# A change to a kernel

A Trainium2 kernel in Tile for eight cores. Each change is traced through the code before it is run; then its result is given, and at the end why.

## The inputs

From the reference program:

~~~python
kernel_name = 'mk_xattn_ffn_d1_seqx_r4_6f6e0c'
~~~

The reference program's inputs, by name, type and shape, before any split over the cores:

~~~text
x: bfloat16 [8, 512, 512]
ctx_512: bfloat16 [8, 1601, 128]
L0_xattn_Wq: bfloat16 [512, 512]
L0_xattn_Wkv_expand: bfloat16 [1024, 128]
L0_xattn_Wout: bfloat16 [512, 512]
L0_ffn_router_w: bfloat16 [4096, 512]
L0_ffn_router_b: bfloat16 [4096]
L0_ffn_expert_w: bfloat16 [8, 512, 512]
L0_ffn_expert_b: bfloat16 [8, 512]
~~~

## The kernel

This version passes the check below.

~~~python
import concourse.bass as bass
from concourse import mybir
from concourse.masks import make_identity
BF = mybir.dt.bfloat16
F32 = mybir.dt.float32
ACT = mybir.ActivationFunctionType
ALU = mybir.AluOpType
PSUM = bass.MemoryType.PSUM
P = 128
EPS = 1e-5
SCALE = 32.0 ** -0.5
GROUP = [list(range(8))]
WARM = 6
LB = 6
XB = (0.0, 0.0)
class Plan:
    def __init__(self):
        self.ops, self.last_w, self.readers = [], {}, {}
    def op(self, eng, dur, fn, r=(), w=(), bias=0.0, lat=0.17):
        i = len(self.ops)
        deps = set()
        for k in r:
            if k in self.last_w:
                deps.add(self.last_w[k])
            self.readers.setdefault(k, []).append(i)
        for k in w:
            if k in self.last_w:
                deps.add(self.last_w[k])
            deps.update(self.readers.pop(k, ()))
            self.last_w[k] = i
        deps.discard(i)
        tiles = []
        for k in list(r) + list(w):
            b = k[0] if isinstance(k, tuple) else k
            if isinstance(b, Slot) and b not in tiles:
                tiles.append(b)
                b.left += 1
        self.ops.append((eng, dur, fn, deps, tiles, bias, lat))
    def schedule(self):
        ops = self.ops
        n = len(ops)
        succ = [[] for _ in range(n)]
        need = [0] * n
        for i, o in enumerate(ops):
            need[i] = len(o[3])
            for d in o[3]:
                succ[d].append(i)
        rank = [0.0] * n
        for i in range(n - 1, -1, -1):
            t = max((rank[j] for j in succ[i]), default=0.0)
            rank[i] = t + ops[i][1] + ops[i][6]
        prio = [rank[i] + ops[i][5] for i in range(n)]
        ready = [0.0] * n
        free = {}
        avail = {}
        for i in range(n):
            if need[i] == 0:
                avail.setdefault(ops[i][0], []).append(i)
        order, start = [], [0.0] * n
        seq = {}
        left = {}
        endt = {}
        count = 0
        while count < n:
            best = None
            for e, lst in avail.items():
                f = free.get(e, 0.0)
                cand = []
                for i in lst:
                    t = max(f, ready[i])
                    ok = True
                    for b in ops[i][4]:
                        if b not in seq_no(self):
                            q = seq.setdefault(b.tag, [])
                            if len(q) >= b.bufs:
                                old = q[len(q) - b.bufs]
                                if left.get(old, old.left) > 0:
                                    ok = False
                                    break
                                t = max(t, endt[old] + 0.17)
                    if ok:
                        cand.append((t, i))
                if not cand:
                    continue
                t0 = min(c[0] for c in cand)
                pick = max((c for c in cand if c[0] <= t0 + 0.02), key=lambda c: (prio[c[1]], -c[1]))
                if best is None or pick[0] < best[0]:
                    best = (pick[0], pick[1], e)
            if best is None:
                for e, lst in avail.items():
                    for i in lst:
                        print(e, [(b.args[3], b.tag, b in seq_no(self), [(x.args[3], left.get(x, x.left)) for x in seq[b.tag]][-3:]) for b in ops[i][4]])
            t, i, e = best
            eng, dur, fn, deps, tiles, bias, lat = ops[i]
            start[i] = t
            free[e] = t + dur
            for b in tiles:
                if b not in seq_no(self):
                    seq_no(self).add(b)
                    seq[b.tag].append(b)
                left[b] = left.get(b, b.left) - 1
                endt[b] = max(endt.get(b, 0.0), t + dur + lat)
            avail[e].remove(i)
            for j in succ[i]:
                need[j] -= 1
                same = ops[j][0] == e
                ready[j] = max(ready[j], t + dur + ((0.06 if same and e != "PE" else 0.0) if same else lat))
                if need[j] == 0:
                    avail.setdefault(ops[j][0], []).append(j)
            order.append(i)
            count += 1
        order.sort(key=lambda i: (start[i], i))
        self.start = start
        self.order = order
        return max(start[i] + ops[i][1] for i in range(n))
def seq_no(plan):
    if not hasattr(plan, "_placed"):
        plan._placed = set()
    return plan._placed
class Slot:
    def __init__(self, pool, shape, dtype, name, tag, bufs=1):
        self.args = (pool, shape, dtype, name, tag, bufs)
        self.tag, self.bufs, self.left, self.tile = tag, bufs, 0, None
    def __getitem__(self, k):
        return self.get()[k]
    def get(self):
        if self.tile is None:
            pool, shape, dtype, name, tag, bufs = self.args
            self.tile = pool.tile(shape, dtype, name=name, tag=tag, bufs=bufs)
        return self.tile
def input_shard_spec():
    eight = ("core_a", "core_b", "hbm")
    return {"x": (eight, None, None), "ctx_512": (eight, None, None)}
def kernel(tc, ins, outs):
    nc = tc.nc
    out = outs[0]
    x, ctx = ins["x"], ins["ctx_512"]
    wq, wkv, wout = ins["L0_xattn_Wq"], ins["L0_xattn_Wkv_expand"], ins["L0_xattn_Wout"]
    rw, rb = ins["L0_ffn_router_w"], ins["L0_ffn_router_b"]
    ew, eb = ins["L0_ffn_expert_w"], ins["L0_ffn_expert_b"]
    ewf = ew.rearrange("e o h -> (e o) h")
    E = mybir.EngineType
    pl = Plan()
    op = pl.op
    with (
        tc.tile_pool(name="const", bufs=1) as cp,
        tc.tile_pool(name="work", bufs=1) as wp,
        tc.tile_pool(name="psum", bufs=1, space=PSUM) as pp,
        tc.manual_schedule(engines={E.PE, E.Activation, E.DVE, E.Pool, E.SP}),
    ):
        V, G, A, T = nc.vector, nc.gpsimd, nc.scalar, nc.tensor
        SY = nc.sync
        def load(dur, fn, w):
            op("DMA", dur, fn, w=w, lat=2.0)
        x_sb = cp.tile([P, 4, 512], BF, name="x_sb")
        wqT = Slot(cp, [P, 4, 512], BF, "wqT", "k0")
        ctxT = cp.tile([P, 1, 512], BF, name="ctxT")
        wkvT = cp.tile([P, 1, 1024], BF, name="wkvT")
        woutT = cp.tile([P, 4, 512], BF, name="woutT")
        rb_bf = cp.tile([P, 4, 8], BF, name="rb_bf")
        rw_all = cp.tile([P, 4, 4, 1024], BF, name="rw_all", tag="big32")
        eb_sb = cp.tile([P, 512], BF, name="eb_sb")
        ewT = [cp.tile([P, 4, 1024], BF, name=f"ewT{c}") for c in range(4)]
        op("DMA", 2.5, lambda: None, w=["dma0"], lat=0.0)
        for t in range(2):
            load(0.4, lambda t=t: A.dma_start(out=x_sb[:, t], in_=x[0, t * P:(t + 1) * P, :]), [("x", t)])
        load(0.45, lambda: SY.dma_start_transpose(out=ctxT[:], in_=ctx[0, 0:512, :]), ["ctxT"])
        load(1.8, lambda: SY.dma_start_transpose(out=wqT[:], in_=wq[:, :]), [(wqT, 0)])
        load(0.9, lambda: SY.dma_start_transpose(out=wkvT[:], in_=wkv[:, :]), ["wkvT"])
        load(0.8, lambda: A.dma_start(out=x_sb[:, 2:4], in_=x[0, 2 * P:4 * P, :].rearrange("(t p) h -> p t h", p=P)),
             [("x", 2), ("x", 3)])
        load(0.25, lambda: A.dma_start(out=rb_bf[:], in_=rb.rearrange("(c p e) -> p c e", c=4, p=P)), ["rb_bf"])
        load(1.8, lambda: SY.dma_start_transpose(out=woutT[:], in_=wout[:, :]), ["woutT"])
        for c in range(4):
            load(3.86, lambda c=c: SY.dma_start_transpose(out=rw_all[:, c], in_=rw[c * 1024:(c + 1) * 1024, :]), [("rw", c)])
        op("Pool", 0.45, lambda: G.memset(eb_sb[:], 0.0), w=["eb"], bias=500)
        def ld_eb():
            for g in range(2):
                SY.dma_start(out=eb_sb[:].rearrange("(j r) o -> j r o", r=32)[:, g, :], in_=eb[4 * g:4 * g + 4, :])
        op("DMA", 0.1, ld_eb, r=[("rw", 3)], w=["eb"], lat=2.0)
        for c in range(4):
            load(3.86, lambda c=c: SY.dma_start_transpose(out=ewT[c][:], in_=ewf[c * 1024:(c + 1) * 1024, :]), [("ew", c)])
        ident = cp.tile([P, P], BF, name="ident")
        op("Pool", 0.6, lambda: make_identity(nc, ident[:]), w=["ident"], bias=400)
        mhalf = cp.tile([P, 2], F32, name="mhalf")
        op("Pool", 0.03, lambda: G.memset(mhalf[:], -0.5), w=["mhalf"], bias=300)
        v = cp.tile([P, 4, 16, 33], BF, name="v")
        op("Pool", 0.28, lambda: G.memset(v[:, :, :, 32:33], 1.0), w=["vones"])
        onecol = [cp.tile([P, 32], BF, name=f"onecol{g}") for g in range(2)]
        for g in range(2):
            op("Pool", 0.06, lambda g=g: (G.memset(onecol[g][:], 0.0), G.memset(onecol[g][:, g:g + 1], 0.5)), w=["onecol"])
        rbias = cp.tile([P, 4, 8], F32, name="rbias")
        op("Pool", 0.15, lambda: G.tensor_copy(out=rbias[:], in_=rb_bf[:]), r=["rb_bf"], w=["rbias"])
        sel = cp.tile([P, 8, P], BF, name="sel")
        def mk_sel():
            G.memset(sel[:], 0.0)
            for e in range(8):
                r = 32 * (e % 4) + e // 4
                G.affine_select(out=sel[:, e], in_=sel[:, e], pattern=[[0, P]], compare_op=ALU.not_equal,
                                fill=1.0, base=-r, channel_multiplier=1)
        op("Pool", 2.8, mk_sel, w=["sel"], bias=-1000)
        warm = cp.tile([P, 512], BF, name="warm")
        op("DVE", 0.27, lambda: V.memset(warm[:], 0.0), w=["warm"], bias=1000)
        def sc_tile(name):
            return Slot(pp, [P, 2, 512], F32, name, "sc", 2)
        def rt_tile(shape, dt, name):
            return Slot(pp, shape, dt, name, "rt", 2)
        def ms_tile(shape, dt, name):
            return Slot(pp, shape, dt, name, "ms", 1)
        wps = sc_tile("wps")
        for _ in range(WARM):
            op("PE", 0.43, lambda: T.matmul(wps[:, 0], lhsT=warm[:, 0:P], rhs=warm[:], start=True, stop=True),
               r=["warm"], w=[(wps, 0)], bias=1000)
        def ln_stats(src, key):
            mv = wp.tile([P, 2], F32, name="bnmv", tag=f"mv{key}")
            rs = wp.tile([P, 1], F32, name="bnrs", tag=f"rs{key}")
            st = wp.tile([P, 6], F32, name="bnst", tag=f"st{key}")
            def f():
                V.bn_stats(out=st[:], in_=src)
                V.bn_aggr(out=mv[:], in_=st[:])
                V.tensor_scalar(out=rs[:], in0=mv[:, 1:2], scalar1=EPS, scalar2=None, op0=ALU.add)
            op("DVE", 1.0, f, r=[key], w=[("mv", key), ("rs", key)])
            op("Pool", 0.51, lambda: G.tensor_tensor(out=rs[:], in0=rs[:], in1=mhalf[:, 0:1], op=ALU.pow), r=["mhalf"], w=[("rs", key)])
            return mv, rs
        def ln_apply(dst, src, mv, rs):
            V.tensor_scalar(out=dst, in0=src, scalar1=mv[:, 0:1], scalar2=rs[:, 0:1], op0=ALU.subtract, op1=ALU.mult)
        xnT = Slot(cp, [P, 4, 512], BF, "xnT", "k4")
        qT = Slot(cp, [P, 4, 512], BF, "qT", "k1")
        kT = Slot(cp, [P, 4, 512], BF, "kT", "k2")
        an = Slot(cp, [P, 4, 512], BF, "an", "k3")
        x1 = cp.tile([P, 4, 512], F32, name="x1")
        hT = cp.tile([P, 4, 512], BF, name="hT")
        def norm(half):
            cold = 1.65 if half == 0 else 1.0
            for t in (2 * half, 2 * half + 1):
                xn = Slot(wp, [P, 512], BF, "xn", "xn", 4)
                mv, rs = ln_stats(x_sb[:, t], ("x", t))
                op("DVE", 0.32, lambda t=t, xn=xn, mv=mv, rs=rs: ln_apply(xn[:], x_sb[:, t], mv, rs),
                   r=[("x", t), ("mv", ("x", t)), ("rs", ("x", t))], w=[(xn, 0)])
                ps = rt_tile([P, 4, P], BF, "mmT")
                def tr(ps=ps, xn=xn):
                    for c in range(4):
                        T.transpose(ps[:, c], xn[:, c * P:(c + 1) * P], ident[:])
                op("PE", 0.26 * cold, tr, r=[(xn, 0), "ident"], w=[(ps, 0)], lat=0.2)
                op("ACT" if (half == 0 and t == 0) else "DVE", 0.34,
                   lambda t=t, ps=ps, a=(half == 0 and t == 0): (A.copy if a else V.tensor_copy)(out=xnT[:, :, t * P:(t + 1) * P], in_=ps[:]),
                   r=[(ps, 0)], w=[(xnT, t)])
            qs = slice(half * 256, half * 256 + 256)
            for c2 in range(2):
                ps = rt_tile([P, 2, 256], F32, "mmq")
                def mm(ps=ps, c2=c2):
                    for i in range(2):
                        c = 2 * c2 + i
                        for h in range(4):
                            T.matmul(ps[:, i], lhsT=wqT[:, h, c * P:(c + 1) * P], rhs=xnT[:, h, qs], start=h == 0, stop=h == 3)
                op("PE", 1.05 * cold, mm, r=[(wqT, 0), (xnT, 2 * half), (xnT, 2 * half + 1)], w=[(ps, 0)], lat=0.2)
                a = half == 0 and c2 == 0
                op("ACT" if a else "DVE", 0.5 if a else 0.6,
                   lambda ps=ps, c2=c2, a=a: (A.copy if a else V.tensor_copy)(out=qT[:, 2 * c2:2 * c2 + 2, qs], in_=ps[:]),
                   r=[(ps, 0)], w=[(qT, half, 2 * c2), (qT, half, 2 * c2 + 1)])
        def k_proj(c2):
            ps = sc_tile("mmk")
            def mm():
                for i in range(2):
                    c = 2 * c2 + i
                    T.matmul(ps[:, i], lhsT=wkvT[:, 0, c * P:(c + 1) * P], rhs=ctxT[:, 0, :], start=True, stop=True)
            op("PE", 0.8, mm, r=["wkvT", "ctxT"], w=[(ps, 0)], lat=0.2)
            op("ACT", 0.9, lambda: A.copy(out=kT[:, 2 * c2:2 * c2 + 2], in_=ps[:]), r=[(ps, 0)], w=[(kT, 2 * c2), (kT, 2 * c2 + 1)])
        def v_proj(k2):
            ps = sc_tile("mmv")
            def mm():
                for i in range(2):
                    k = 2 * k2 + i
                    T.matmul(ps[:, i], lhsT=ctxT[:, 0, k * P:(k + 1) * P], rhs=wkvT[:, 0, 512:1024], start=True, stop=True)
            op("PE", 0.7, mm, r=["wkvT", "ctxT"], w=[(ps, 0)], lat=0.2)
            op("DVE", 1.13, lambda: V.tensor_copy(out=v[:, 2 * k2:2 * k2 + 2, :, 0:32], in_=ps[:].rearrange("p i (h d) -> p i h d", h=16)),
               r=[(ps, 0), "vones"], w=[("v", k2)])
        def attention(half):
            q0 = half * 256
            rounds = [[(0, q0, 256), (1, q0, 256)]] if half else []
            rounds.append([(2 * half, q0, 256), (2 * half + 1, q0 + P, P)])
            for c in range(4):
                pts = {}
                used = []
                for rd in rounds:
                    n = sum(r[2] for r in rd)
                    for pr in range(2):
                        ps = sc_tile("sc")
                        def mm(ps=ps, rd=rd, pr=pr, c=c):
                            off = 0
                            for (kt, qs, qn) in rd:
                                for j in range(2):
                                    b = 32 * (2 * pr + j)
                                    T.matmul(ps[:, j, off:off + qn], lhsT=kT[b:b + 32, c, kt * P:(kt + 1) * P],
                                             rhs=qT[b:b + 32, c, qs:qs + qn], start=True, stop=True)
                                off += qn
                        op("PE", 0.33, mm, r=[(kT, c), (qT, half, c)], w=[(ps, 0)], lat=0.2, bias=-4 * c)
                        pt = Slot(wp, [P, 2, 512], BF, "pt", "pt", 6)
                        op("ACT", 0.07 + 2 * n * 0.00083, lambda ps=ps, pt=pt, n=n: A.activation(
                            out=pt[:, :, 0:n], in_=ps[:, :, 0:n], func=ACT.Exp, scale=SCALE), r=[(ps, 0)], w=[(pt, 0)], bias=-4 * c)
                        if rd is rounds[-1]:
                            def msk(pt=pt):
                                dg = pt[:, :, 0:512].rearrange("p j (b q) -> p j b q", q=256)[:, :, :, 0:P]
                                G.affine_select(out=dg, in_=dg, pattern=[[0, 2], [0, 2], [1, P]], compare_op=ALU.is_ge,
                                                fill=0.0, base=0, channel_multiplier=-1)
                            op("Pool", 0.58, msk, w=[(pt, 0)], bias=-4 * c)
                        used.append((pt, 0))
                        off = 0
                        for (kt, qs, qn) in rd:
                            for s in range(qn // P):
                                qt = (qs - q0) // P + s
                                for j in range(2):
                                    pts.setdefault((qt, 2 * pr + j), []).append((kt, pt, j, off + s * P))
                            off += qn
                po = Slot(pp, [P, 2, 4, 33], F32, "po", "po", 1)
                def pv(po=po, pts=pts, c=c):
                    for qt in range(2):
                        for j in range(4):
                            lst = pts[(qt, j)]
                            for i, (kt, pt, jj, o) in enumerate(lst):
                                T.matmul(po[:, qt, j, :], lhsT=pt[:, jj, o:o + P], rhs=v[:, kt, 4 * c + j, :],
                                         start=i == 0, stop=i == len(lst) - 1)
                op("PE", 0.8 if half else 0.34, pv, r=used + [("v", k) for k in range(half + 1)], w=[(po, 0)], lat=0.2)
                def fin(po=po, c=c):
                    rc = wp.tile([P, 2, 4, 1], F32, name="rc", tag="rc", bufs=2)
                    V.reciprocal(out=rc[:], in_=po[:, :, :, 32:33])
                    V.tensor_tensor(
                        out=an[:, 2 * half:2 * half + 2, c * P:(c + 1) * P].rearrange("p t (j d) -> p t j d", d=32),
                        in0=po[:, :, :, 0:32], in1=rc[:].to_broadcast([P, 2, 4, 32]), op=ALU.mult)
                op("DVE", 0.6, fin, r=[(po, 0)], w=[(an, half, c)])
        def tail(half):
            for t in (2 * half, 2 * half + 1):
                ps = ms_tile([P, 4, P], BF, "mmT")
                def tr(ps=ps, t=t):
                    for c in range(4):
                        T.transpose(ps[:, c], an[:, t, c * P:(c + 1) * P], ident[:])
                op("PE", 0.3, tr, r=[(an, half, c) for c in range(4)], w=[(ps, 0)], lat=0.2)
                aT = Slot(wp, [P, 4, P], BF, "aT", "aT", 2)
                op("ACT", 0.48, lambda ps=ps, aT=aT: A.copy(out=aT[:], in_=ps[:]), r=[(ps, 0)], w=[(aT, 0)])
                ps2 = rt_tile([P, 512], F32, "mmo")
                def mm(ps2=ps2, aT=aT):
                    for c in range(4):
                        T.matmul(ps2[:], lhsT=aT[:, c], rhs=woutT[:, c], start=c == 0, stop=c == 3)
                op("PE", 1.05, mm, r=[(aT, 0), "woutT"], w=[(ps2, 0)], lat=0.2)
                op("DVE", 0.6, lambda ps2=ps2, t=t: V.tensor_tensor(out=x1[:, t], in0=ps2[:], in1=x_sb[:, t], op=ALU.add),
                   r=[(ps2, 0), ("x", t)], w=[("x1", t)])
                mv, rs = ln_stats(x1[:, t], ("x1", t))
                hn = Slot(wp, [P, 512], BF, "hn", "hn", 2)
                op("DVE", 0.46, lambda t=t, hn=hn, mv=mv, rs=rs: ln_apply(hn[:], x1[:, t], mv, rs),
                   r=[("x1", t), ("mv", ("x1", t)), ("rs", ("x1", t))], w=[(hn, 0)])
                ps3 = ms_tile([P, 4, P], BF, "mmT")
                def tr3(ps3=ps3, hn=hn):
                    for c in range(4):
                        T.transpose(ps3[:, c], hn[:, c * P:(c + 1) * P], ident[:])
                op("PE", 0.26, tr3, r=[(hn, 0)], w=[(ps3, 0)], lat=0.2)
                op("DVE", 0.34, lambda t=t, ps3=ps3: V.tensor_copy(out=hT[:, :, t * P:(t + 1) * P], in_=ps3[:]),
                   r=[(ps3, 0)], w=[("hT", t)])
        def router(half, pc):
            qs = slice(half * 256, half * 256 + 256)
            for oc in range(4):
                L = Slot(wp, [P, 8, 256], BF, "L", "L", LB)
                mk = Slot(wp, [P, 8, 256], BF, "mk", "mk", LB)
                for ep in range(4):
                    ps = rt_tile([P, 2, 256], F32, "mmr")
                    def mm(ps=ps, oc=oc, ep=ep):
                        wv = rw_all[:, oc].rearrange("p h (o e) -> p h o e", e=8)
                        for i in range(2):
                            for h in range(4):
                                T.matmul(ps[:, i], lhsT=wv[:, h, :, 2 * ep + i], rhs=hT[:, h, qs], start=h == 0, stop=h == 3)
                    op("PE", 1.06, mm, r=[("rw", oc), ("hT", 2 * half), ("hT", 2 * half + 1)], w=[(ps, 0)], lat=0.2)
                    def ev(ps=ps, oc=oc, ep=ep, L=L):
                        for i in range(2):
                            e = 2 * ep + i
                            A.activation(out=L[:, e], in_=ps[:, i], func=ACT.Identity, bias=rbias[:, oc, e:e + 1])
                    op("ACT", 0.72, ev, r=[(ps, 0), "rbias"], w=[(L, ep // 2)])
                st = {}
                def top0(L=L, st=st):
                    a4 = wp.tile([P, 4, 256], BF, name="a4", tag="a4")
                    b4 = wp.tile([P, 4, 256], BF, name="b4", tag="b4")
                    V.tensor_tensor(out=a4[:], in0=L[:, 0:4], in1=L[:, 4:8], op=ALU.max)
                    V.tensor_tensor(out=b4[:], in0=L[:, 0:4], in1=L[:, 4:8], op=ALU.min)
                    m, lo = a4, b4
                    for w in (2, 1):
                        hi2 = wp.tile([P, w, 256], BF, name=f"hi{w}", tag=f"hi{w}")
                        t2 = wp.tile([P, w, 256], BF, name=f"t{w}", tag=f"t{w}")
                        u2 = wp.tile([P, w, 256], BF, name=f"u{w}", tag=f"u{w}")
                        lo2 = wp.tile([P, w, 256], BF, name=f"lo{w}", tag=f"lo{w}")
                        V.tensor_tensor(out=hi2[:], in0=m[:, 0:w], in1=m[:, w:2 * w], op=ALU.max)
                        V.tensor_tensor(out=t2[:], in0=m[:, 0:w], in1=m[:, w:2 * w], op=ALU.min)
                        V.tensor_tensor(out=u2[:], in0=lo[:, 0:w], in1=lo[:, w:2 * w], op=ALU.max)
                        V.tensor_tensor(out=lo2[:], in0=t2[:], in1=u2[:], op=ALU.max)
                        m, lo = hi2, lo2
                    s = wp.tile([P, 1, 256], BF, name="s", tag="s", bufs=2)
                    V.tensor_tensor(out=s[:], in0=m[:], in1=lo[:], op=ALU.add)
                    V.tensor_scalar(out=s[:], in0=s[:], scalar1=0.5, scalar2=None, op0=ALU.mult)
                    st["s"], st["lo"] = s, lo
                op("DVE", 3.9, top0, r=[(L, 0), (L, 1)], w=["top", (st_key := ("st", half, oc))])
                for g in range(2):
                    es = slice(4 * g, 4 * g + 4)
                    op("DVE", 0.62, lambda es=es, L=L, mk=mk, st=st: V.tensor_tensor(
                        out=mk[:, es], in0=L[:, es], in1=st["lo"][:].to_broadcast([P, 4, 256]), op=ALU.is_ge),
                       r=[(L, g), st_key], w=[(mk, g), ("topd", g)])
                    pl.readers.setdefault("top", []).append(len(pl.ops) - 1)
                    op("Pool", 2.07, lambda es=es, L=L, st=st: G.tensor_tensor(
                        out=L[:, es], in0=L[:, es], in1=st["s"][:].to_broadcast([P, 4, 256]), op=ALU.subtract),
                       r=[st_key], w=[(L, g)])
                    op("ACT", 0.92, lambda es=es, L=L: A.activation(out=L[:, es], in_=L[:, es], func=ACT.Tanh), w=[(L, g)])
                    op("DVE", 0.62, lambda es=es, L=L, mk=mk: V.tensor_tensor(
                        out=L[:, es], in0=L[:, es], in1=mk[:, es], op=ALU.mult), r=[(mk, g)], w=[(L, g)])
                    def cs(oc=oc, g=g, L=L, mk=mk):
                        for i, src in enumerate((mk, L)):
                            for j in range(4):
                                T.matmul(pc[32 * j:32 * j + 32, :], lhsT=onecol[g][:], rhs=src[:, 4 * g + j, :],
                                         start=oc == 0 and i == 0 and g == 0, stop=oc == 3 and i == 1 and g == 1)
                    op("PE", 0.4, cs, r=[(mk, g), (L, g), "onecol"] + [(an, 1, c) for c in range(4)], w=[(pc, 0)], lat=0.2)
        def expert(half, pc):
            qs = slice(half * 256, half * 256 + 256)
            csb = Slot(wp, [P, 256], BF, "csb", "csb", 2)
            op("DVE", 0.33, lambda: V.tensor_copy(out=csb[:], in_=pc[:]), r=[(pc, 0)], w=[(csb, 0)])
            y = sc_tile("y")
            for t in range(2):
                op("PE", 0.26, lambda t=t: T.matmul(y[:, t], lhsT=csb[:, t * P:(t + 1) * P], rhs=eb_sb[:], start=True, stop=False),
                   r=[(csb, 0), "eb"], w=[(y, t)], lat=0.2)
            chs = []
            for ep in range(4):
                ch = Slot(cp, [P, 2, 4, 256], BF, "ch", f"k{ep}")
                chs.append(ch)
                ps = ms_tile([P, 2, 256], F32, "cbp")
                def bc(ps=ps, ep=ep):
                    for i in range(2):
                        T.matmul(ps[:, i], lhsT=sel[:, 2 * ep + i], rhs=csb[:], start=True, stop=True)
                op("PE", 0.27, bc, r=[(csb, 0), "sel"], w=[(ps, 0)], lat=0.2)
                cb = Slot(wp, [P, 2, 256], BF, "cb", "cb", 2)
                op("ACT", 0.48, lambda ps=ps, cb=cb: A.copy(out=cb[:], in_=ps[:]), r=[(ps, 0)], w=[(cb, 0)])
                for i in range(2):
                    op("DVE", 0.6, lambda i=i, ch=ch, cb=cb: V.tensor_tensor(
                        out=ch[:, i], in0=hT[:, :, qs], in1=cb[:, i:i + 1].to_broadcast([P, 4, 256]), op=ALU.mult),
                       r=[(cb, 0), ("hT", 2 * half), ("hT", 2 * half + 1)], w=[(ch, i)])
            for t in range(2):
                for ep in range(4):
                    for i in range(2):
                        def mm(ch=chs[ep], ep=ep, i=i, t=t):
                            for h in range(4):
                                T.matmul(y[:, t], lhsT=ch[:, i, h, t * P:(t + 1) * P], rhs=ewT[ep][:, h, i * 512:i * 512 + 512],
                                         start=False, stop=ep == 3 and i == 1 and h == 3)
                        op("PE", 1.05, mm, r=[(chs[ep], i), ("ew", ep)], w=[(y, t)], lat=0.2, bias=XB[half])
                g = 2 * half + t
                op("DVE", 0.6, lambda t=t, g=g: V.tensor_tensor(out=yo[:, g], in0=y[:, t], in1=x1[:, g], op=ALU.add),
                   r=[(y, t), ("x1", g)], w=[(yo, g)])
                op("OUT", 3.0, lambda: None, r=[(yo, g)], w=[("ev", g)], lat=2.0)
                op("OUT", 3.1, lambda: None, r=[("ev", g)], w=[("out", g)], lat=2.0)
        yo = Slot(cp, [P, 4, 512], BF, "yo", "k4")
        norm(0)
        k_proj(0)
        v_proj(0)
        k_proj(1)
        attention(0)
        norm(1)
        v_proj(1)
        tail(0)
        attention(1)
        tail(1)
        pcs = [Slot(pp, [P, 256], F32, "pc", "po", 1) for _ in range(2)]
        router(0, pcs[0])
        router(1, pcs[1])
        expert(0, pcs[0])
        expert(1, pcs[1])
        print('MODEL', pl.schedule())
        for i in pl.order:
            pl.ops[i][2]()
        yo = yo.get()
        every = cp.tile([P, 4, 8, 512], BF, name="every", tag="big32")
        with tc.collective(replica_groups=GROUP, shared_outs=[every[:]], sems=4) as cc:
            for t in range(4):
                inc = cc.remote_dma_broadcast_einops(every[:, t], yo[:, t], remote_sem=cc.sems[t],
                                                     repeat="R p f -> S p R f")
                cc.wait_inc(cc.sems[t], inc, acquire=[every[:, t]])
        for t in range(4):
            SY.dma_start(out=out[:, t * P:(t + 1) * P, :].rearrange("r p o -> p r o"), in_=every[:, t])
~~~

## The check

Each version is built for the chip and then run in the instruction-level simulator with its race detector on. The run must end, and the outputs must be finite and agree with the reference within bounds. A version can fail by a data race, a semaphore race, a deadlock, NaN or inf, wrong values, a read of memory that it has not written, or a refusal by the build. The simulator fills memory that was never written with NaN and refuses most reads of bytes that still belong to an earlier tile. Tile gives a tile its slot at its first write; tiles of one tag take their slots in the order in which the code first writes them, while other ready work may be reordered; a deadlock over slots is found when the kernel is built.

## Change 1, to the kernel above

~~~diff
--- before.py
+++ after.py
@@ -12,12 +12,39 @@
 GROUP = [list(range(8))]
 WARM = 6
 LB = 6
-XB = (0.0, 0.0)
+BIAS = {
+    'a0ACT': 4.3, 'a0DVE': -15.9, 'a0PE': -156.7, 'a0Pool': -255.6, 'a1ACT': 165.2, 'a1DVE': -320.8, 'a1PE':
+    -399.2, 'a1Pool': -69.1, 'kvACT': -60.4, 'kvDVE': 514.7, 'kvPE': 454.5, 'n0DVE': 260.9, 'n0PE': 208.3,
+    'n0Pool': 85.1, 'n1DVE': -110.7, 'n1PE': -144.5, 'n1Pool': 301.6, 'r0ACT': -354.8, 'r0DVE': -731.7,
+    'r0PE': -554.8, 'r0Pool': -944.9, 'r1ACT': 108.9, 'r1DVE': 3.2, 'r1PE': 150.8, 'r1Pool': 149.0, 't0ACT':
+    433.4, 't0DVE': 353.2, 't0PE': 336.8, 't0Pool': 556.3, 't1ACT': 754.8, 't1DVE': 264.6, 't1PE': 114.3,
+    't1Pool': 504.6, 'v1DVE': 101.1, 'v1PE': -207.0, 'x0ACT': -530.5, 'x0DVE': 168.4, 'x0PE': 17.4, 'x1ACT':
+    143.0, 'x1DVE': 54.6, 'x1PE': -248.2, 'y0DVE': -223.7, 'y0OUT': 174.0, 'y0PE': -84.6, 'y1DVE': -284.5,
+    'y1OUT': -72.3, 'y1PE': -584.8
+}
+PICK = {
+    'kv7': 'DVE', 'n113': 'ACT', 'n114': 'ACT', 'n115': 'ACT', 'r025': 'DVE', 'r026': 'DVE', 'r028': 'DVE',
+    'r030': 'Pool', 'r038': 'Pool', 'r040': 'Pool', 'r046': 'Pool', 'r048': 'Pool', 'r053': 'DVE', 'r054':
+    'Pool', 'r056': 'Pool', 'r161': 'DVE', 'r162': 'Pool', 'r163': 'DVE', 'r164': 'Pool', 'r171': 'DVE',
+    'r172': 'Pool', 'r176': 'DVE', 'r184': 'DVE', 'r185': 'DVE', 'r187': 'DVE', 'r188': 'Pool', 't017': 'DVE',
+    't019': 'DVE', 't122': 'ACT', 't124': 'ACT', 'v116': 'ACT', 'x0101': 'Pool', 'x089': 'ACT', 'x092':
+    'Pool', 'x094': 'Pool', 'x098': 'Pool', 'x1102': 'ACT', 'x1105': 'Pool', 'x1107': 'Pool', 'x1109': 'DVE',
+    'x1111': 'Pool', 'x1112': 'DVE'
+}
 class Plan:
     def __init__(self):
         self.ops, self.last_w, self.readers = [], {}, {}
+        self.label = ""
+        self.lab = []
+        self.flex, self.nflex = {}, 0
     def op(self, eng, dur, fn, r=(), w=(), bias=0.0, lat=0.17):
         i = len(self.ops)
+        if isinstance(eng, dict):
+            self.nflex += 1
+            tag = f"{self.label}{self.nflex}"
+            self.flex[tag] = (i, eng, fn)
+            pick = PICK.get(tag, next(iter(eng)))
+            dur, fn, eng = eng[pick], (lambda g=fn, e=pick: g(e)), pick
         deps = set()
         for k in r:
             if k in self.last_w:
@@ -35,7 +62,8 @@
             if isinstance(b, Slot) and b not in tiles:
                 tiles.append(b)
                 b.left += 1
-        self.ops.append((eng, dur, fn, deps, tiles, bias, lat))
+        self.ops.append((eng, dur, fn, deps, tiles, bias + BIAS.get(self.label + eng, 0.0), lat))
+        self.lab.append(self.label)
     def schedule(self):
         ops = self.ops
         n = len(ops)
@@ -86,10 +114,6 @@
                 pick = max((c for c in cand if c[0] <= t0 + 0.02), key=lambda c: (prio[c[1]], -c[1]))
                 if best is None or pick[0] < best[0]:
                     best = (pick[0], pick[1], e)
-            if best is None:
-                for e, lst in avail.items():
-                    for i in lst:
-                        print(e, [(b.args[3], b.tag, b in seq_no(self), [(x.args[3], left.get(x, x.left)) for x in seq[b.tag]][-3:]) for b in ops[i][4]])
             t, i, e = best
             eng, dur, fn, deps, tiles, bias, lat = ops[i]
             start[i] = t
@@ -112,7 +136,7 @@
         order.sort(key=lambda i: (start[i], i))
         self.start = start
         self.order = order
-        return max(start[i] + ops[i][1] for i in range(n))
+        return max(start[i] + ops[i][1] + ops[i][6] for i in range(n))
 def seq_no(plan):
     if not hasattr(plan, "_placed"):
         plan._placed = set()
@@ -150,6 +174,10 @@
     ):
         V, G, A, T = nc.vector, nc.gpsimd, nc.scalar, nc.tensor
         SY = nc.sync
+        def copy(e, out, in_):
+            (A.copy if e == "ACT" else V.tensor_copy)(out=out, in_=in_)
+        def tt(e, **kw):
+            (G if e == "Pool" else V).tensor_tensor(**kw)
         def load(dur, fn, w):
             op("DMA", dur, fn, w=w, lat=2.0)
         x_sb = cp.tile([P, 4, 512], BF, name="x_sb")
@@ -222,8 +250,8 @@
             op("DVE", 1.0, f, r=[key], w=[("mv", key), ("rs", key)])
             op("Pool", 0.51, lambda: G.tensor_tensor(out=rs[:], in0=rs[:], in1=mhalf[:, 0:1], op=ALU.pow), r=["mhalf"], w=[("rs", key)])
             return mv, rs
-        def ln_apply(dst, src, mv, rs):
-            V.tensor_scalar(out=dst, in0=src, scalar1=mv[:, 0:1], scalar2=rs[:, 0:1], op0=ALU.subtract, op1=ALU.mult)
+        def ln_apply(dst, src, mv, rs, e="DVE"):
+            (G if e == "Pool" else V).tensor_scalar(out=dst, in0=src, scalar1=mv[:, 0:1], scalar2=rs[:, 0:1], op0=ALU.subtract, op1=ALU.mult)
         xnT = Slot(cp, [P, 4, 512], BF, "xnT", "k4")
         qT = Slot(cp, [P, 4, 512], BF, "qT", "k1")
         kT = Slot(cp, [P, 4, 512], BF, "kT", "k2")
@@ -235,15 +263,14 @@
             for t in (2 * half, 2 * half + 1):
                 xn = Slot(wp, [P, 512], BF, "xn", "xn", 4)
                 mv, rs = ln_stats(x_sb[:, t], ("x", t))
-                op("DVE", 0.32, lambda t=t, xn=xn, mv=mv, rs=rs: ln_apply(xn[:], x_sb[:, t], mv, rs),
+                op({"DVE": 0.32, "Pool": 0.55}, 0, lambda e, t=t, xn=xn, mv=mv, rs=rs: ln_apply(xn[:], x_sb[:, t], mv, rs, e),
                    r=[("x", t), ("mv", ("x", t)), ("rs", ("x", t))], w=[(xn, 0)])
                 ps = rt_tile([P, 4, P], BF, "mmT")
                 def tr(ps=ps, xn=xn):
                     for c in range(4):
                         T.transpose(ps[:, c], xn[:, c * P:(c + 1) * P], ident[:])
                 op("PE", 0.26 * cold, tr, r=[(xn, 0), "ident"], w=[(ps, 0)], lat=0.2)
-                op("ACT" if (half == 0 and t == 0) else "DVE", 0.34,
-                   lambda t=t, ps=ps, a=(half == 0 and t == 0): (A.copy if a else V.tensor_copy)(out=xnT[:, :, t * P:(t + 1) * P], in_=ps[:]),
+                op({"DVE": 0.34, "ACT": 0.48}, 0, lambda e, t=t, ps=ps: copy(e, xnT[:, :, t * P:(t + 1) * P], ps[:]),
                    r=[(ps, 0)], w=[(xnT, t)])
             qs = slice(half * 256, half * 256 + 256)
             for c2 in range(2):
@@ -254,9 +281,7 @@
                         for h in range(4):
                             T.matmul(ps[:, i], lhsT=wqT[:, h, c * P:(c + 1) * P], rhs=xnT[:, h, qs], start=h == 0, stop=h == 3)
                 op("PE", 1.05 * cold, mm, r=[(wqT, 0), (xnT, 2 * half), (xnT, 2 * half + 1)], w=[(ps, 0)], lat=0.2)
-                a = half == 0 and c2 == 0
-                op("ACT" if a else "DVE", 0.5 if a else 0.6,
-                   lambda ps=ps, c2=c2, a=a: (A.copy if a else V.tensor_copy)(out=qT[:, 2 * c2:2 * c2 + 2, qs], in_=ps[:]),
+                op({"DVE": 0.6, "ACT": 0.48}, 0, lambda e, ps=ps, c2=c2: copy(e, qT[:, 2 * c2:2 * c2 + 2, qs], ps[:]),
                    r=[(ps, 0)], w=[(qT, half, 2 * c2), (qT, half, 2 * c2 + 1)])
         def k_proj(c2):
             ps = sc_tile("mmk")
@@ -265,7 +290,7 @@
                     c = 2 * c2 + i
                     T.matmul(ps[:, i], lhsT=wkvT[:, 0, c * P:(c + 1) * P], rhs=ctxT[:, 0, :], start=True, stop=True)
             op("PE", 0.8, mm, r=["wkvT", "ctxT"], w=[(ps, 0)], lat=0.2)
-            op("ACT", 0.9, lambda: A.copy(out=kT[:, 2 * c2:2 * c2 + 2], in_=ps[:]), r=[(ps, 0)], w=[(kT, 2 * c2), (kT, 2 * c2 + 1)])
+            op({"ACT": 0.9, "DVE": 1.13}, 0, lambda e: copy(e, kT[:, 2 * c2:2 * c2 + 2], ps[:]), r=[(ps, 0)], w=[(kT, 2 * c2), (kT, 2 * c2 + 1)])
         def v_proj(k2):
             ps = sc_tile("mmv")
             def mm():
@@ -273,7 +298,7 @@
                     k = 2 * k2 + i
                     T.matmul(ps[:, i], lhsT=ctxT[:, 0, k * P:(k + 1) * P], rhs=wkvT[:, 0, 512:1024], start=True, stop=True)
             op("PE", 0.7, mm, r=["wkvT", "ctxT"], w=[(ps, 0)], lat=0.2)
-            op("DVE", 1.13, lambda: V.tensor_copy(out=v[:, 2 * k2:2 * k2 + 2, :, 0:32], in_=ps[:].rearrange("p i (h d) -> p i h d", h=16)),
+            op({"DVE": 1.13, "ACT": 0.93}, 0, lambda e: copy(e, v[:, 2 * k2:2 * k2 + 2, :, 0:32], ps[:].rearrange("p i (h d) -> p i h d", h=16)),
                r=[(ps, 0), "vones"], w=[("v", k2)])
         def attention(half):
             q0 = half * 256
@@ -336,7 +361,7 @@
                         T.transpose(ps[:, c], an[:, t, c * P:(c + 1) * P], ident[:])
                 op("PE", 0.3, tr, r=[(an, half, c) for c in range(4)], w=[(ps, 0)], lat=0.2)
                 aT = Slot(wp, [P, 4, P], BF, "aT", "aT", 2)
-                op("ACT", 0.48, lambda ps=ps, aT=aT: A.copy(out=aT[:], in_=ps[:]), r=[(ps, 0)], w=[(aT, 0)])
+                op({"ACT": 0.48, "DVE": 0.34}, 0, lambda e, ps=ps, aT=aT: copy(e, aT[:], ps[:]), r=[(ps, 0)], w=[(aT, 0)])
                 ps2 = rt_tile([P, 512], F32, "mmo")
                 def mm(ps2=ps2, aT=aT):
                     for c in range(4):
@@ -353,7 +378,7 @@
                     for c in range(4):
                         T.transpose(ps3[:, c], hn[:, c * P:(c + 1) * P], ident[:])
                 op("PE", 0.26, tr3, r=[(hn, 0)], w=[(ps3, 0)], lat=0.2)
-                op("DVE", 0.34, lambda t=t, ps3=ps3: V.tensor_copy(out=hT[:, :, t * P:(t + 1) * P], in_=ps3[:]),
+                op({"DVE": 0.34, "ACT": 0.48}, 0, lambda e, t=t, ps3=ps3: copy(e, hT[:, :, t * P:(t + 1) * P], ps3[:]),
                    r=[(ps3, 0)], w=[("hT", t)])
         def router(half, pc):
             qs = slice(half * 256, half * 256 + 256)
@@ -368,11 +393,14 @@
                             for h in range(4):
                                 T.matmul(ps[:, i], lhsT=wv[:, h, :, 2 * ep + i], rhs=hT[:, h, qs], start=h == 0, stop=h == 3)
                     op("PE", 1.06, mm, r=[("rw", oc), ("hT", 2 * half), ("hT", 2 * half + 1)], w=[(ps, 0)], lat=0.2)
-                    def ev(ps=ps, oc=oc, ep=ep, L=L):
+                    def ev(en, ps=ps, oc=oc, ep=ep, L=L):
                         for i in range(2):
                             e = 2 * ep + i
-                            A.activation(out=L[:, e], in_=ps[:, i], func=ACT.Identity, bias=rbias[:, oc, e:e + 1])
-                    op("ACT", 0.72, ev, r=[(ps, 0), "rbias"], w=[(L, ep // 2)])
+                            if en == "ACT":
+                                A.activation(out=L[:, e], in_=ps[:, i], func=ACT.Identity, bias=rbias[:, oc, e:e + 1])
+                            else:
+                                V.tensor_scalar(out=L[:, e], in0=ps[:, i], scalar1=rbias[:, oc, e:e + 1], scalar2=None, op0=ALU.add)
+                    op({"ACT": 0.72, "DVE": 0.68}, 0, ev, r=[(ps, 0), "rbias"], w=[(L, ep // 2)])
                 st = {}
                 def top0(L=L, st=st):
                     a4 = wp.tile([P, 4, 256], BF, name="a4", tag="a4")
@@ -401,22 +429,22 @@
                         out=mk[:, es], in0=L[:, es], in1=st["lo"][:].to_broadcast([P, 4, 256]), op=ALU.is_ge),
                        r=[(L, g), st_key], w=[(mk, g), ("topd", g)])
                     pl.readers.setdefault("top", []).append(len(pl.ops) - 1)
-                    op("Pool", 2.07, lambda es=es, L=L, st=st: G.tensor_tensor(
+                    op({"Pool": 2.07, "DVE": 0.62}, 0, lambda e, es=es, L=L, st=st: tt(e,
                         out=L[:, es], in0=L[:, es], in1=st["s"][:].to_broadcast([P, 4, 256]), op=ALU.subtract),
                        r=[st_key], w=[(L, g)])
                     op("ACT", 0.92, lambda es=es, L=L: A.activation(out=L[:, es], in_=L[:, es], func=ACT.Tanh), w=[(L, g)])
-                    op("DVE", 0.62, lambda es=es, L=L, mk=mk: V.tensor_tensor(
+                    op({"DVE": 0.62, "Pool": 2.07}, 0, lambda e, es=es, L=L, mk=mk: tt(e,
                         out=L[:, es], in0=L[:, es], in1=mk[:, es], op=ALU.mult), r=[(mk, g)], w=[(L, g)])
                     def cs(oc=oc, g=g, L=L, mk=mk):
                         for i, src in enumerate((mk, L)):
                             for j in range(4):
                                 T.matmul(pc[32 * j:32 * j + 32, :], lhsT=onecol[g][:], rhs=src[:, 4 * g + j, :],
                                          start=oc == 0 and i == 0 and g == 0, stop=oc == 3 and i == 1 and g == 1)
-                    op("PE", 0.4, cs, r=[(mk, g), (L, g), "onecol"] + [(an, 1, c) for c in range(4)], w=[(pc, 0)], lat=0.2)
+                    op("PE", 0.3, cs, r=[(mk, g), (L, g), "onecol"] + [(an, 1, c) for c in range(4)], w=[(pc, 0)], lat=0.2)
         def expert(half, pc):
             qs = slice(half * 256, half * 256 + 256)
             csb = Slot(wp, [P, 256], BF, "csb", "csb", 2)
-            op("DVE", 0.33, lambda: V.tensor_copy(out=csb[:], in_=pc[:]), r=[(pc, 0)], w=[(csb, 0)])
+            op({"DVE": 0.33, "ACT": 0.27}, 0, lambda e: copy(e, csb[:], pc[:]), r=[(pc, 0)], w=[(csb, 0)])
             y = sc_tile("y")
             for t in range(2):
                 op("PE", 0.26, lambda t=t: T.matmul(y[:, t], lhsT=csb[:, t * P:(t + 1) * P], rhs=eb_sb[:], start=True, stop=False),
@@ -431,11 +459,12 @@
                         T.matmul(ps[:, i], lhsT=sel[:, 2 * ep + i], rhs=csb[:], start=True, stop=True)
                 op("PE", 0.27, bc, r=[(csb, 0), "sel"], w=[(ps, 0)], lat=0.2)
                 cb = Slot(wp, [P, 2, 256], BF, "cb", "cb", 2)
-                op("ACT", 0.48, lambda ps=ps, cb=cb: A.copy(out=cb[:], in_=ps[:]), r=[(ps, 0)], w=[(cb, 0)])
+                op({"ACT": 0.48, "DVE": 0.6}, 0, lambda e, ps=ps, cb=cb: copy(e, cb[:], ps[:]), r=[(ps, 0)], w=[(cb, 0)])
                 for i in range(2):
-                    op("DVE", 0.6, lambda i=i, ch=ch, cb=cb: V.tensor_tensor(
+                    op({"DVE": 0.6, "Pool": 2.07}, 0, lambda e, i=i, ch=ch, cb=cb: tt(e,
                         out=ch[:, i], in0=hT[:, :, qs], in1=cb[:, i:i + 1].to_broadcast([P, 4, 256]), op=ALU.mult),
                        r=[(cb, 0), ("hT", 2 * half), ("hT", 2 * half + 1)], w=[(ch, i)])
+            pl.label = f"y{half}"
             for t in range(2):
                 for ep in range(4):
                     for i in range(2):
@@ -443,29 +472,41 @@
                             for h in range(4):
                                 T.matmul(y[:, t], lhsT=ch[:, i, h, t * P:(t + 1) * P], rhs=ewT[ep][:, h, i * 512:i * 512 + 512],
                                          start=False, stop=ep == 3 and i == 1 and h == 3)
-                        op("PE", 1.05, mm, r=[(chs[ep], i), ("ew", ep)], w=[(y, t)], lat=0.2, bias=XB[half])
+                        op("PE", 1.05, mm, r=[(chs[ep], i), ("ew", ep)], w=[(y, t)], lat=0.2)
                 g = 2 * half + t
                 op("DVE", 0.6, lambda t=t, g=g: V.tensor_tensor(out=yo[:, g], in0=y[:, t], in1=x1[:, g], op=ALU.add),
                    r=[(y, t), ("x1", g)], w=[(yo, g)])
                 op("OUT", 3.0, lambda: None, r=[(yo, g)], w=[("ev", g)], lat=2.0)
                 op("OUT", 3.1, lambda: None, r=[("ev", g)], w=[("out", g)], lat=2.0)
         yo = Slot(cp, [P, 4, 512], BF, "yo", "k4")
+        pl.label = "n0"
         norm(0)
+        pl.label = "kv"
         k_proj(0)
         v_proj(0)
         k_proj(1)
+        pl.label = "a0"
         attention(0)
+        pl.label = "n1"
         norm(1)
+        pl.label = "v1"
         v_proj(1)
+        pl.label = "t0"
         tail(0)
+        pl.label = "a1"
         attention(1)
+        pl.label = "t1"
         tail(1)
         pcs = [Slot(pp, [P, 256], F32, "pc", "po", 1) for _ in range(2)]
+        pl.label = "r0"
         router(0, pcs[0])
+        pl.label = "r1"
         router(1, pcs[1])
+        pl.label = "x0"
         expert(0, pcs[0])
+        pl.label = "x1"
         expert(1, pcs[1])
-        print('MODEL', pl.schedule())
+        pl.schedule()
         for i in pl.order:
             pl.ops[i][2]()
         yo = yo.get()
~~~

### Trace

1. The hunks in order.
 - Constants: `XB` goes, and `BIAS` and `PICK` arrive.
 - `Plan`: gains `label`, `lab` and `flex`. `op` accepts a dict of engines, and priorities get `BIAS`. The debug print is dropped, and the return value adds latency.
 - Helpers: `copy`, `tt`, and `ln_apply(..., e)`.
 - `norm`, `k_proj`, `v_proj`, `tail`: PSUM evacuations become flexible between ACT and DVE (tags rt, sc, ms).
 - `router`: `ev`, subtract and mult become flexible. The `cs` duration changes from 0.4 to 0.3.
 - `expert`: `csb`, `cb` and `ch` become flexible, and the label changes to `y{half}`.
 - Calls: labels are set before each phase.

2. Does every `PICK` name an engine that its op's dict holds? `nflex` counts over the whole program.
 - norm(0) takes 1–6, and kv takes 7 (k), 8 (v), 9 (k). `kv7: DVE` is in `{"ACT","DVE"}`.
 - norm(1) takes 10–15. Numbers 13, 14 and 15 are an xnT copy and two qT copies, so ACT is present. v1 is 16, with ACT present.
 - t0 takes 17–20: 17 and 19 are aT, DVE present. t1 takes 21–24: 22 and 24 are hT, ACT present.
 - r0 starts at 25 with eight per `oc`: four `ev`, then sub, mult, sub, mult. 25, 26 and 28 are `ev` on DVE. 30, 38, 40, 46, 48, 54 and 56 are mults on Pool. 53 is a sub on DVE.
 - r1 starts at 57: subs 61, 63, 71, 85 and 87 go to DVE; mults 62, 64, 72 and 88 to Pool; `ev` 76 and 84 to DVE.
 - x0 starts at 89 (csb, ACT). 92, 94, 98 and 101 are `ch` on Pool. x1 starts at 102 (csb, ACT). 105, 107 and 111 are `ch` on Pool; 109 and 112 are `cb` on DVE.
 No lookup `eng[pick]` misses.

3. Does the wrapper bind the right function? `dur, fn, eng = eng[pick], (lambda g=fn, e=pick: g(e)), pick` evaluates its right side first, so `g` is the original callable. The loop variables in the new lambdas are defaults. `k_proj`, `v_proj` and `csb` close over locals of one call. In `ev` the engine is `en`, so `e = 2 * ep + i` does not overwrite it. Binding is sound.

4. Are the new operands legal? The Trainium skill's PSUM page says GpSimd cannot touch PSUM.
 - The Pool picks read `L`, `mk`, `hT` and `cb`, all in SBUF. No `ln_apply` is picked for Pool.
 - DVE `ev` is `V.tensor_scalar(out=L[:, e], in0=ps[:, i], scalar1=rbias[...], scalar2=None, op0=ALU.add)`: one PSUM tensor and one fp32 `[P,1]` scalar, the same sum as Identity plus bias.
 - ACT copies of `ps` into `v` move [128, 2, 16, 32] with equal shapes on both sides, two banks read, writing SBUF.
 Legal throughout.

5. Does moving work change data dependences? `deps` come from `r` and `w`, whose keys stay as they were. `L` goes sub, Tanh, mult by the `(L, g)` chain. `start[j]` is at least the predecessor's start plus its duration, so the sort by start emits producers first. Cross-engine waits are generated from the accesses. Emission in another order therefore cannot lose a wait.

6. The unmodelled tile is `s`, tag "s" with `bufs=2`, allocated inside `top0`. Could `top0` number n+2 be emitted before a subtract of number n? That could be a slot deadlock at build. `w=["top", ...]` chains tops in program order, r0 then r1.
 - On r0 Pool, a waiting sub has rank about 2.24+1.09+2.24 plus its cs tail. An earlier mult has 2.24 plus up to two more cs at 0.5. Subs therefore precede queued mults, and a sub waits at most about one running Pool op of 2.07 plus its sibling.
 - Two tops later is at least 3.9+1.24+3.9 away.
 - Middle trip, r0 oc1: subs 37 and 39 start about 0 to 4 µs after its top; the top of oc3 starts more than 6 µs after.
 - Boundary: sub 53 on DVE has bias -731.7 and r1's top has +3.2. After the mask ops, the next top is ready at +0.06, outside the `t0 + 0.02` window, so the idle gap goes to sub 53. Sub 55 on Pool meets no r1 Pool work until the r1 top and tanh are over.
 - Last: the r1 oc1 subs 69 (Pool, r1 bias 149.0) and 71 (DVE) have two tops of room.
 The estimate holds, though by timing rather than by a dependence.

7. The other tiles in `top0` (`a4`, `lo1` and so on, one buffer): `lo` is read by the mask ops, and `pl.readers.setdefault("top", []).append(...)` makes the next top depend on both. The appended index is still the mask op, because the append comes before the flexible subtract. Closed.

8. Could the biases drive the planner into `best is None`, an unpack of None?
 - `L` has `LB = 6` slots for eight tiles. The seventh and eighth wait for the first two placed. Trouble needs r1's first `L` within the first two, since r1's top waits for all r0 tops. r1 needs `("hT", 2)` and `("hT", 3)`, after attention(1) and tail(1). r0 needs only half 0 and rw chunks, and fills PE during the long tail(1) chain. Two r0 tiles ahead of r1 is the expected order.
 - `pc` has one buffer in tag po. r0's `cs` come far earlier than r1's, so `pcs[0]` is placed first; r1's `cs` then wait until csb of x0 is copied.
 - `ch` in k0..k3: x1's `csb` needs all r1 `cs`, after x0 has started. x0's PE bias is 17.4 against -248.2 for x1, so x0's four slots should be taken first.
 Not proved exactly, but no crossing appears.

9. PSUM accumulation: `cs` writes `(pc, 0)` each time, so the chain stays in program order and the `start` matmul on each quadrant comes first. In `y`, `(y, t)` keeps the bias matmul with `start=True` ahead of the experts. The shorter 0.3 touches the model only.

10. Weighing. No operand, binding or dependence is broken. The riskiest new access is the slot reuse of `s` under delayed subtracts on Pool and DVE. The chain on "top", with the mask ops as its readers, spaces the tops far enough for subs that outrank mults. What remains is a possible slot cycle from the strong biases, not shown by the lines. The forecast is a pass.

Verdict before the run: it passes the check (chance of passing: 84 in 100).

### Result

The version deadlocked.

~~~text
concourse.bass_interp.DeadlockException: Deadlock detected!
Tile s_1435 (needed by I-1436, InstTensorTensor from kernel.py::422) is waiting for a slot of tag 's' (without tag= or offset=, a tile's tag is its name) of pool 'work' (bufs=2); all of that tag's slots are held by s_1219, s_1321.
Tile cb_1490 (needed by I-1491, InstTensorCopy from kernel.py::178) is waiting for a slot of tag 'cb' (without tag= or offset=, a tile's tag is its name) of pool 'work' (bufs=2); all of that tag's slots are held by cb_1458, cb_1476.
If the tiles on a line above must be live at the same time, raise bufs= for their tag or give some of them another tag.
Core 0, ins I-1437, InstTensorScalarPtr from kernel.py::423 deadlocked waiting for instruction I-1436, InstTensorTensor from kernel.py::422 to complete in instruction I-1437
Core 0, ins I-1466, InstTensorTensor from kernel.py::180 deadlocked waiting for instruction I-1437, InstTensorScalarPtr from kernel.py::423 to start in instruction I-1466
Core 0, ins I-1470, InstTensorScalarPtr from kernel.py::402 deadlocked waiting for instruction I-1466, InstTensorTensor from kernel.py::180 to start in instruction I-1470
Core 0, ins I-1471, InstTensorScalarPtr from kernel.py::402 deadlocked waiting for instruction I-1470, InstTensorScalarPtr from kernel.py::402 to start in instruction I-1471
Core 0, ins I-1479, InstTensorTensor from kernel.py::428 deadlocked waiting for instruction I-1471, InstTensorScalarPtr from kernel.py::402 to start in instruction I-1479
Core 0, ins I-1485, InstTensorTensor from kernel.py::180 deadlocked waiting for instruction I-1479, InstTensorTensor from kernel.py::428 to start in instruction I-1485
Core 0, ins I-1492, InstTensorTensor from kernel.py::428 deadlocked waiting for instruction I-1485, InstTensorTensor from kernel.py::180 to start in instruction I-1492
[cut]
~~~

## Trying a fix

The message leaves `s_1435` without a slot behind `s_1219` and `s_1321`. The slots held by `cb_1458` and `cb_1476` prove that r0's `cs` have run, so all three belong to r1. On DVE, an `ev` pair (`I-1470`, `I-1471`) follows `I-1437`; it must be op 84 of oc3, making `s_1435` oc2's and `s_1219` oc0's. Oc0's readers, subs 61 and 63, are `PICK`ed to DVE. At least one is queued behind oc2's top: "top" waits only for masks, and `s` is no `Slot`, so the planner ignores its lifetime. Step 6's timing estimate missed that. The waiting `cb_1490` likely follows, since `ch` work on DVE is also stuck. Capacity must cover this order; `bufs=4` holds every r1 `s` and leaves the plan unchanged, whereas modelling `s` would re-time it.

~~~diff
--- before.py
+++ after.py
@@ -419,5 +419,5 @@
                         V.tensor_tensor(out=lo2[:], in0=t2[:], in1=u2[:], op=ALU.max)
                         m, lo = hi2, lo2
-                    s = wp.tile([P, 1, 256], BF, name="s", tag="s", bufs=2)
+                    s = wp.tile([P, 1, 256], BF, name="s", tag="s", bufs=4)
                     V.tensor_tensor(out=s[:], in0=m[:], in1=lo[:], op=ALU.add)
                     V.tensor_scalar(out=s[:], in0=s[:], scalar1=0.5, scalar2=None, op0=ALU.mult)
~~~

With four slots, each r1 top reuses only an r0 slot, and the message shows that all r0 tiles had been released, since both slots were held by r1. The planner's order is untouched. Two more tiles of 512 bytes add 1 KiB per partition to roughly 199 KiB, below about 208 KiB usable. The `cb` wait should clear with DVE, because `cb` is modelled. A fault later in the program could still be hidden. Chance of passing: 91 in 100.

The patched version passed the check.

The pass confirms that four slots suffice for this plan; the patched version was not run on a chip. The patch cures the fault: the queued subtracts no longer share a slot with the top in front of them. It gives up 1 KiB per partition and keeps every table entry. The planner still does not count `s`, so other tables could ask for more; making `s` a `Slot` read by the subtracts is the other place to mend.

## Why change 1 failed

A rotating slot is free only when every reader of its old tile has run, and here each engine keeps the planner's order. A new tile's first write must therefore not hold up, as an earlier instruction of the same engine or through a chain of waits, a reader whose tile holds the slot it needs. `schedule` counts slots for `Slot` objects alone; a plain tile that one op writes and other ops read is covered by the planner, when a later op reuses its slot, only where the keys in `r` and `w` order that reuse. `s` comes from `wp.tile` inside `top0`, and no key makes a later top wait for the subtracts that read `s`. Before the change every subtract stood on Pool and no phase biases existed; the order stayed within two slots by timing alone.

On a chip. The build stops while the instructions are being ordered, so no program exists and nothing reaches a chip.

The trace in hindsight. Step 6 picked the right place and asked the right question, then closed it by estimate: "The estimate holds, though by timing rather than by a dependence." It assumed that subtracts keep near their top, although `prio[i] = rank[i] + ops[i][5]` adds biases of hundreds to ranks measured in microseconds. That Pool gets no r1 router work before r1's first top is over does follow from the dependences. That the tanh must be over too does not: sub 69 on Pool waits for the oc1 top and for no tanh. The step gave "two tops of room" to the r1 oc1 subs and left out those of r1 oc0. Within one router the bias on DVE is the same, so a ready top, with its longer chain, outranks a waiting subtract, and x0's DVE entry 168.4 beats r1's 3.2 for the gaps. The `L` slots make the seventh and eighth tiles wait only for the first two placed, so they do not forbid a third `s`.

Step 7 is right: the mask ops are the readers of `lo1` outside `top0`, and the other one-buffer tiles are used only inside it, on DVE. Step 8's "no crossing appears" concerned modelled Slots and did not treat `cb`; the planner finished, and the pass with the same plan bears the step out. Step 10 ranked the risk first yet counted the mask ops as protection, though they read `lo`, not `s`.

To carry over. When a change re-prioritises or re-assigns engines in a hand-made schedule, list each rotating tile that the planner does not model. For each, require a planned dependence from every reader to the write that reuses its slot, or enough slots that no such reuse can meet a waiting reader, or check in the final order that no such reader waits for that write, directly or through other work. A write that stands earlier on another engine is harmless where the reader can still run; estimated timing does not close the question.
